# A change to a kernel

A Trainium2 kernel in raw Bass. Each change is traced through the code before it is run; then its result is given, and at the end why.

## The inputs

From the reference program:

~~~python
kernel_name = 'mk_xattn_ffn_d2_seqx_r8_12bbb5'
~~~

The reference program's inputs, by name, type and shape:

~~~text
x: float32 [4, 512, 128]
ctx_1024: float32 [4, 32, 128]
L0_xattn_ln_m_g: float32 [128]
L0_xattn_ln_m_b: float32 [128]
L0_xattn_ln_l_g: float32 [128]
L0_xattn_ln_l_b: float32 [128]
L0_xattn_Wq: float32 [128, 1024]
L0_xattn_Wkv: float32 [128, 2048]
L0_xattn_Wout: float32 [1024, 128]
L0_ffn_router_w: float32 [128, 8]
L0_ffn_router_b: float32 [8]
L0_ffn_w1: float32 [8, 128, 1024]
L0_ffn_w2: float32 [8, 512, 128]
L1_xattn_w_q: float32 [128, 128]
L1_xattn_w_kv: float32 [128, 16]
L1_xattn_w_concat: float32 [128, 128]
L1_ffn_Wr: float32 [128, 8]
L1_ffn_Wg: float32 [8, 128, 256]
L1_ffn_Wu: float32 [8, 128, 256]
L1_ffn_Wd: float32 [8, 256, 128]
~~~

## The kernel

This version passes the check below. Parts that the changes do not touch are left out, as marked.

~~~python
from contextlib import ExitStack
import concourse.bass as bass
from concourse import mybir
F32 = mybir.dt.float32
F32R = mybir.dt.float32r
I32 = mybir.dt.int32
U32 = mybir.dt.uint32
ALU = mybir.AluOpType
ACT = mybir.ActivationFunctionType
AX = mybir.AxisListType
P = 128
BANK = 512
EPS = 1e-5
class Steps:
    def __init__(self, sem, names):
        self.sem, self.names = sem, names
    def at(self, run, name):
        return self.sem, run * len(self.names) + self.names.index(name) + 1
# ... lines 19 to 28 left out
def build(nc, x, ctx, lnm_g, lnm_b, lnl_g, lnl_b, Wq, Wkv, Wout, rw, rb, w1, w2, cq, ckv, cc, Wr, Wg, Wu, Wd, out):
    B, S, D = x.shape
    M = ctx.shape[1]
    INNER = Wq.shape[1]
# ... lines 33 to 38 left out
    DC = D // HC
    TPB = S // P
    NT = B * TPB
# ... lines 42 to 45 left out
    ROW = D + 2
# ... lines 47 to 49 left out
    FIRST = [(0, *(-(-((w + 1) * k * S - E * (P - 1)) // P) - w for k in KNOWN[w][:-1])) for w in range(2)]
# ... lines 51 to 57 left out
    with ExitStack() as stack:
        def sb(name, *shape, dt=F32):
            return stack.enter_context(nc.sbuf_tensor(name, [P, *shape], dt))
        def sem(name):
            return stack.enter_context(nc.semaphore(name))
        X = sb("X", NT, D)
        NRM = sb("NRM", TPB, ROW)
        WC = sb("WC", 4, D)
        WKREP = WC[:, 3, :]
        CTX, CTXN, CT = (WC[:, i, :] for i in range(3))
        STATS = sb("STATS", B, TPB, 6)
        MV = sb("MV", B, TPB, 2)
        RSTD = sb("RSTD", B, TPB)
        NMR = sb("NMR", B, TPB)
        MINUS_HALF = sb("MINUS_HALF", TPB)
        IDENT = sb("IDENT", P)
        ONES = sb("ONES", P)
        GAINS = sb("GAINS", 4)
        GROWS = WC[0:4, 3, :]
        XT = sb("XT", S)
        CTH = sb("CTH", P, dt=F32R)
# ... lines 79 to 85 left out
        OWN_TILE = sb("OWN_TILE", TPB)
# ... lines 87 to 93 left out
        PT = sb("PT", 4, KT, S)
        PTT = PT[:, :, :, :].rearrange("p a k n -> p (a k n)").rearrange("p (r t h n) -> p r t h n", r=2, t=KT, h=2)
        PTC = sb("PTC", 2, 2, S)
        WA = PT[:, 0:2, :, :].rearrange("p a k n -> p (a k n)")[:, 0:3 * INNER]
# ... lines 98 to 118 left out
        NUMBERS = [sb(f"NUMBERS_{w}", LIST_ROWS[i] // P, dt=I32)[:, :] for i, w in enumerate("bd")]
# ... lines 120 to 129 left out
        with ExitStack() as first:
            def sb1(name, *shape):
                return first.enter_context(nc.sbuf_tensor(name, [P, *shape], F32R))
            WH = sb1("WH", 3, INNER)
            WL = sb1("WL", 3, INNER)
            XTH = sb1("XTH", 2, S)
# ... lines 136 to 163 left out
        PSUM = stack.enter_context(nc.psum_tensor("PSUM", [P, 8, BANK], F32))
# ... lines 165 to 172 left out
        NORM2 = [NORMS[B + b].rearrange("p (t n) -> p t n", t=TPB) for b in range(B - 1)] + [NRM[:, :, :]]
# ... lines 174 to 176 left out
        def dram(name, rows, width):
            return nc.dram_tensor(name, [rows, width], F32, kind="Internal").ap()
        LIST = [dram("lists_b", E * N + TILES_B * P, ROW), dram("lists_d", E * N + TILES_D * P, ROW)]
        RES = [dram("results_b", N + LIST_ROWS[0], D), dram("results_d", 2 * N + LIST_ROWS[1], D)]
        x_v = x.rearrange("b (p t) d -> p b t d", p=P)
        out_v = out.rearrange("b (p t) d -> p b t d", p=P)
# ... lines 183 to 189 stand in the diff
        s_x = [sem(f"list_tile_{i}") for i in range(8)]
        s_y = [sem(f"result_rows_{i}") for i in range(8)]
        s_back = [[sem(f"back_b{b}") for b in range(B)], [sem(f"back_d{b}") for b in range(B)]]
        s_stored = sem("stored")
        CONST = Steps(sem("consts"), ["ident0", "ident", "half", "ones", "empty", "numbers", "topt", "minus0", "rows0", "spread0",
                                      "minus1", "minus2", "own", "rows1", "rows", "rows_c0", "rows_c1", "rows_c", "iota2", "iota1",
# ... lines 196 to 202 stand in the diff
        RUN_OF = {name: i for i, name in enumerate(runs)}
        LN = Steps(sem("ln"), ["stats", "aggr"])
        LNP = Steps(sem("ln_pool"), ["eps", "less", "rstd", "bias"])
        s_nrm = sem("normed")
# ... lines 207 to 213 stand in the diff
        TURN_OF = {name: i + 1 for i, name in enumerate(turns)}
        s_tr = sem("lane_turned")
        CTD = Steps(sem("ctx_dve"), ["ct", "low", "raw"])
        s_cth = sem("ctx_high")
        XTD = Steps(sem("features_dve"), ["feat", "low"])
        s_xth = sem("features_high")
        s_wh, s_wl = sem("weights_high"), sem("weights_low")
        s_const_r = sem("rounded_consts")
        s_spread = sem("spread")
        s_kc, s_kch, s_kcf = sem("context_keys"), sem("context_keys_high"), sem("context_keys_kept")
        s_vctx, s_vc = sem("v_ctx"), sem("v_ctx_kept")
        s_vp, s_v = sem("values"), sem("values_kept")
# ... lines 226 to 234 left out
        R0 = ["xf", "logits", "top", "eq", "tie", "first", "hot", "diff", "run0", "run1", "run2", "run3", "place",
              "share", "slotf", "slot", "sum", "rc", "row0", "wt0"]
        R1 = ["logits", "top", "eq", "tie", "first", "hot", "rest", "top2", "eq2", "tie2", "first2", "hot2",
# ... lines 238 to 262 left out
        CPA = [Steps(sem(f"c_act{b}"), ["feat", "q", "toprow", "exp0", "exp1"]) for b in range(B)]
        CPD = [Steps(sem(f"c_dve{b}"), ["top0", "top1", "rec", "normed"]) for b in range(B)]
        s_cadd = sem("c_added")
        TAKES_BANKS = {"values", "context_values", "qk", "top", "max_turn", "scores", "context_scores", "context_sums", "spread", "out", "a_turn", "r0_turn", "r0_logits", "r0_run"}
        ITERATION = (
            "E A B PC CA0 C CA1 O0 ADD CS V qk p0 p1 t0 s0 t1 p2 t2 D s1 t3 p3 t4 P0 P2 s2 s3 rows mt O1 OUT "
# ... lines 269 to 277 left out
        for b in range(B + 1):
            i = b * PAIRS
            if 2 <= b:
                put(i, "A", "r0_slot", b - 2)
                put(i, "D", "r0_send", b - 2)
            if b == B:
                break
            if b + 1 < B:
                put(i, "E", "a_stats", b + 1)
                put(i, "A", "a_rstd", b + 1)
                put(i + 1, "D", "a_out", b + 1)
                put(i + 3, "C", "a_turn", b + 1)
                put(i + 3, "D", "a_split", b + 1)
                for kt in range(KT):
                    put(i + 4 + kt, "V", "values", (b + 1, kt))
            for g in (2 * b - 1, 2 * b):
                if g >= 0:
# ... lines 295 to 300 left out
                    put(k + 2, "ADD", "add", g)
            if b > 0:
                put(i + 4, "E", "r0_stats", b - 1)
                put(i + 4, "A", "r0_rstd", b - 1)
                put(i + 4, "D", "r0_out", b - 1)
                put(i + 5, "D", "r0_turn", b - 1)
                put(i + 6, "B", "r0_logits", b - 1)
                put(i + 6, "C", "r0_top", b - 1)
# ... lines 309 to 316 stand in the diff
                if at[0] == "s":
                    order.append(("scores", (i, int(at[1]))))
                elif at in ("qk", "mt") and i + 1 < ALL:
# ... lines 320 to 325 stand in the diff
                    order.append(("rows", i - 1))
                else:
                    order += beside[i].get(at, [])
        last = 2 * B - 1
        for at in ITERATION:
            order += beside[ALL].get(at, [])
# ... lines 332 to 336 left out
        rest += [("kv", 0), ("kv_kept", 0), ("spread", GROUP * last, 0, 2), ("spread", GROUP * last + 2, 4, 2), ("ex", 0), ("ex", 1),
                 ("ek", 0), ("ek", 1), ("e_tables", 3), ("out", last, 0, 1), ("add", last), ("ew", 0), ("ew", 1), ("eg", 0), ("r0_stats", b),
# ... lines 339 to 345 left out
        for name, a in order:
# ... lines 347 to 359 left out
        SCORED = {step: i + 1 for i, step in enumerate(scored)}
# ... lines 361 to 387 left out
        def tile_banks(which, j):
            if which == 0:
                return (3 if j == 1 else 7, (2, 0)[j % 2], (6, 5)[j % 2]) if j < EARLY[0] else (6 + j % 2, (2, 0)[j % 2], 4 + j % 2)
            return (6, 5)[j] if j < 2 else 7, j % 3, (6, 3)[j % 2], 4 + j % 2
        def fetched(g):
            return s_x[g % 8], 16 * (g // 8 + 1)
# ... lines 394 to 405 stand in the diff
            sp.dma_start(WOUT[:, :, :], Wout.rearrange("(c p) n -> p c n", p=P)).then_inc(ld_wout, 16)
            sp.dma_start(RW[:, 0, :], rw).then_inc(ld_r, 16)
            sp.dma_start(RW[:, 1, :], Wr).then_inc(ld_r, 16)
            sp.dma_start(RB[:, :], rb.rearrange("(a e) -> a e", a=1).broadcast_to([P, E])).then_inc(ld_r, 16)
            sp.wait_ge(*CONST.at(0, "empty"))
            for which in range(2):
# ... lines 412 to 416 left out
            sp.wait_ge(*CTD.at(0, "raw"))
# ... lines 418 to 422 left out
            for which in range(2):
                view = LIST[which].rearrange("(n p) w -> p n w", p=P)
                sp.wait_ge(cleared[which], 64)
                with nc.allow_non_contiguous_dma(reason="one number of each row"):
                    sp.dma_start(view[:, :, D:D + 1], NUMBERS[which].bitcast(F32).unsqueeze(2)).then_inc(cleared[which], 16)
# ... lines 428 to 434 left out
            def gates_of(first, end):
                sp.dma_start(W1G.rearrange("p (e n) -> p e n", e=E)[:, first:end, :],
                             w1[first:end, :, 0:F_B].rearrange("e p n -> p e n")).then_inc(ld_w1, 16)
# ... lines 438 to 441 left out
            for which in range(2):
                FF, n_tiles, before = stage(which)
                for j in range(n_tiles):
# ... lines 445 to 453 left out
                    at = sp.value_load(ROW_OF[0:1, j:j + 1], min_val=0, max_val=E * N + (n_tiles - 1) * P)
                    sp.dma_start(XG[:, (before + j) % RING, :], LIST[which][bass.ds(at, P), :]).then_inc(s_x[(before + j) % 8], 16)
                for g in range(before + n_tiles - 8, before + n_tiles):
# ... lines 457 to 466 left out
                if which == 0:
                    sp.wait_ge(s_dn, TILES_B)
                    for i, w in enumerate((Wg, Wu)):
# ... lines 470 to 474 left out
            for b in range(B):
                sp.wait_ge(s_taken[1], B + b + 1)
                sp.dma_start(out_v[:, b], X[:, b * TPB:(b + 1) * TPB, :]).then_inc(s_stored, 16)
            sp.wait_ge(s_stored, 16 * B)
        def pool_program(pool):
            pool.memset(IDENT[:, :], 0.0).then_inc(CONST.sem, 1)
# ... lines 481 to 483 left out
            pool.memset(MINUS_HALF[:, :], -0.5).then_inc(CONST.sem, 1)
# ... lines 485 to 490 left out
            def constants():
# ... lines 492 to 499 left out
                pool.tensor_tensor(OWN_TILE[:, :], IDENT[:, 0:TPB], IDENT[:, DH:DH + TPB], ALU.add).then_inc(CONST.sem, 1)
# ... lines 501 to 538 left out
            def scale_and_bias(lane, made, normed, run, j, n, twice=False):
                pool.wait_ge(*lane.at(run, "aggr"))
                if run:
                    pool.wait_ge(normed, run)
                if twice:
                    pool.tensor_scalar(RSTD[:, j, 0:n], MV[:, j, 0:n, 1], 1.0 + EPS, EPS * EPS, ALU.mult, ALU.add).then_inc(made.sem, 1)
                else:
                    pool.tensor_scalar(RSTD[:, j, 0:n], MV[:, j, 0:n, 1], EPS, None, ALU.add).then_inc(made.sem, 1)
                pool.tensor_scalar(NMR[:, j, 0:n], MV[:, j, 0:n, 0], -1.0, None, ALU.mult).then_inc(made.sem, 1)
                pool.wait_ge(*made.at(run, "eps"))
                pool.tensor_tensor(RSTD[:, j, 0:n], RSTD[:, j, 0:n], MINUS_HALF[:, 0:n], ALU.pow).then_inc(made.sem, 1)
                pool.wait_ge(*made.at(run, "rstd"))
                pool.tensor_tensor(NMR[:, j, 0:n], NMR[:, j, 0:n], RSTD[:, j, 0:n], ALU.mult).then_inc(made.sem, 1)
            def send(which, b, rows, parts):
                for k, t in parts:
                    pool.indirect_dma_start(
                        LIST[which], bass.IndirectOffsetOnAxis(ap=SLOT[:, b % 2, k, t:t + 1].bitcast(U32), axis=0),
                        rows[k][:, t, :], None).then_inc(s_sent[which][b % 2], 16)
            def scatter(which, j):
                g = stage(which)[2] + j
                pool.wait_ge(s_ysc, g + 1)
# ... lines 560 to 567 stand in the diff
                    scale_and_bias(LN, LNP, s_nrm, RUN_OF["a", a], 0, TPB, twice=True)
                elif name == "r0_rstd":
                    scale_and_bias(LN, LNP, s_nrm, RUN_OF["r0", a], 0, TPB)
                elif name == "r0_send":
                    pool.wait_ge(cleared[0], 80)
                    pool.wait_ge(*RD0.at(a, "wt0"))
                    send(0, a, [NRM], [(0, t) for t in range(TPB)])
                elif name == "scores" and a[1] in ((1, 2, 3) if a[0] < ALL - 1 else (1,)):
# ... lines 576 to 583 left out
                    pool.tensor_tensor(PSUMS[:, i % 2], PTT[:, i % 2, 0] if kt == 1 else PSUMS[:, i % 2], PTT[:, i % 2, kt],
                                       ALU.add).then_inc(s_ps, 1)
# ... lines 586 to 605 left out
                elif name == "kv_spread":
                    pool.wait_ge(*CD.at(0, "mask4"))
                    for b in range(B):
                        pool.tensor_tensor(KBD[:, b, :, :], CMASK4[:, :].unsqueeze(2).broadcast_to([P, 4, M]),
                                           KREP[:, b * M:(b + 1) * M].unsqueeze(1).broadcast_to([P, 4, M]), ALU.mult).then_inc(s_kb, 1)
                        pool.tensor_tensor(VBD[:, b, :].rearrange("p (h d) -> p h d", h=4),
                                           ROWS_F[:, GROUP, 0:4].unsqueeze(2).broadcast_to([P, 4, DC]),
                                           VREP[:, b, :].unsqueeze(1).broadcast_to([P, 4, DC]), ALU.mult).then_inc(s_vb, 1)
# ... lines 614 to 617 left out
            for name, a in order_c:
                if name == "c_scale":
                    scale_and_bias(LNB[a], LNBP[a], s_nrmb[a], 0, a, TPB)
                elif name == "r_scale":
                    scale_and_bias(LNB[a], LNBP[a], s_nrmb[a], 1, a, TPB)
                elif name == "w_split":
# ... lines 624 to 628 left out
                    pool.tensor_tensor(WGUL[:, cols], WGUALL[:, cols], WGUH[:, cols].bitcast(F32), ALU.subtract).then_inc(CMASKS.sem, 1)
# ... lines 630 to 638 left out
        def scalar_program(act):
            def normalise(run, j, src, dst, n, made=LNP, normed=s_nrm):
                act.wait_ge(*made.at(run, "bias"))
                for t in range(n):
                    last = act.activation(dst(t), src(t), ACT.Identity, scale=RSTD[:, j, t:t + 1], bias=NMR[:, j, t:t + 1])
                last.then_inc(normed, 1)
            def x_of(b):
# ... lines 646 to 652 stand in the diff
            def round_context_keys(part):
                act.wait_ge(s_kc, part + 1)
                act.activation(KCH[:, part * GROUP:(part + 1) * GROUP, :].rearrange("p n m -> p (n m)"), PSUM[:, 7 - part, :],
                               ACT.Copy).then_inc(s_kch, 1)
            def keep_weights(j):
                if j in (0, EARLY[0]):
                    act.wait_ge(*(TABLES if j else EARLY_TABLES).at(0, "w_of"))
# ... lines 660 to 664 left out
                act.activation(WS[:, 2 * (j % 2):2 * (j % 2) + 2, :], BIG[:, 0:2, bass.ds(at, BANK)], ACT.Copy).then_inc(s_ws, 1)
            def silu(which, j):
                FF, n_tiles, before = stage(which)
# ... lines 668 to 672 left out
            def round_x(j):
                g = TILES_B + j
                act.wait_ge(s_tx, g + 1)
                act.activation(XGTH[:, g % 3, :], PSUM[:, tile_banks(1, j)[0], 0:P], ACT.Copy).then_inc(s_ws, 1)
            def keep_hidden(j):
                g = TILES_B + j
                act.wait_ge(s_th, j + 1)
                act.activation(HIDT[:, j % 4, 0:F_D], PSUM[:, tile_banks(1, j)[3], 0:F_D], ACT.Copy).then_inc(s_ht, 1)
            def experts(which, first):
                n_tiles = stage(which)[1]
                if which == 0:
                    keep_weights(first)
                    keep_weights(first + 1)
                if which == 1:
                    round_x(first)
                    round_x(first + 1)
                for j in range(first, n_tiles + which):
                    if j < n_tiles:
                        silu(which, j)
                    if which == 1 and j + 2 < n_tiles:
                        round_x(j + 2)
                    if which == 0 and j + 2 < n_tiles:
# ... lines 695 to 705 stand in the diff
                if b >= 2:
# ... lines 707 to 714 stand in the diff
            for name, a, place, banks in order_a:
                if name == "values":
                    b, kt = a
                    act.wait_ge(s_vp, b * KT + kt + 1)
                    if b >= 2:
                        act.wait_ge(s_pv, (b - 1) * PAIRS)
                    act.activation(V[:, b % 2, kt, :].rearrange("p (a n) -> p a n", a=2), PSUM[:, place:place + 2, :],
                                   ACT.Copy).then_inc(s_v, 1)
                elif name == "context_values":
                    act.wait_ge(s_vctx, 1)
                    act.activation(VC[:, :, :, :].rearrange("p (a b) g n -> p a (b g n)", a=2), PSUM[:, place:place + 2, :],
                                   ACT.Copy).then_inc(s_vc, 1)
                elif name == "context_keys":
                    round_context_keys(a)
                elif name == "spread_rounded":
                    act.wait_ge(*CONST.at(0, "spread"))
                    act.activation(SPREAD[:, :, :], SPREAD_F, ACT.Copy).then_inc(s_const_r, 1)
                elif name == "qk":
# ... lines 733 to 735 left out
                    act.activation(QH[:, a % 2, :], PSUM[:, place, :], ACT.Copy).then_inc(s_qkh, 1)
                    act.activation(KH[:, a % 2, :], PSUM[:, place + 1, :], ACT.Copy).then_inc(s_qkh, 1)
                    if a >= GROUP:
                        act.wait_ge(s_sc, context_of(a // GROUP - 1))
                    act.activation(QF[:, a % GROUP, :], PSUM[:, place, :], ACT.Copy).then_inc(s_qkh, 1)
                elif name == "max_turn":
# ... lines 742 to 746 left out
                    for t in range(TPB):
                        last = act.activation(TOPROW[:, a % GROUP, t * P:(t + 1) * P], PSUM[:, place, 0:P], ACT.Copy,
                                              scale=OWN_TILE[:, t:t + 1])
                    last.then_inc(s_toprow, 1)
                elif name == "scores":
# ... lines 752 to 756 left out
                    if i < 2 and kt == 0:
                        act.wait_ge(s_wl, 3)
                    if i == 1 and kt == 0:
                        act.wait_ge(s_const_r, 2)
                    act.activation(PTT[:, i % 2, kt], PSUM[:, place:place + 2, :], ACT.Exp, scale=DH ** -0.5).then_inc(s_exp, 1)
                elif name == "context_scores":
# ... lines 763 to 766 left out
                    act.activation(PTC[:, a % 2], PSUM[:, place:place + 2, :], ACT.Exp, scale=DH ** -0.5).then_inc(s_exp, 1)
                elif name == "pv" and a[1] == KT - 1:
# ... lines 769 to 772 left out
                    act.activation(OT[:, i % OTS, :], PSUM[:, 6, :], ACT.Copy).then_inc(s_ot, 1)
                elif name == "one_over" and a[1] == 0:
# ... lines 775 to 778 left out
                    act.activation(REC[0:64, :], PSUM[0:64, 7, :], ACT.Copy).then_inc(s_half, 1)
                elif name == "one_over" and a[1] == 3:
# ... lines 781 to 784 left out
                    act.activation(RECS[0:64, :], REC[0:64, :], ACT.Copy).then_inc(s_rech, 1)
                elif name == "a_split":
                    split_features(a)
                elif name == "a_out":
                    if a >= 3:
                        act.wait_ge(*rows_done(0, a - 3))
                    act.wait_ge(s_tr, TURN_OF["a", a] - 1)
                    normalise(RUN_OF["a", a], 0, x_of(a), nrm, TPB)
                elif name == "r0_out":
                    if a >= 1:
                        act.wait_ge(*rows_done(0, a - 1))
                    act.wait_ge(s_tr, TURN_OF["r0", a] - 1)
# ... lines 797 to 805 left out
            for name, a in order_c:
                if name == "c_norm":
                    normalise(0, a, x_of(a), lambda t: NORM[a][:, t, 0:D], TPB, LNBP[a], s_nrmb[a])
                elif name == "c_feat":
                    act.wait_ge(*CPP[a].at(0, "turn"))
                    act.activation(FEAT[a], PSUM[:, 6, :], ACT.Copy).then_inc(CPA[a].sem, 1)
                elif name == "c_q":
                    act.wait_ge(*CPP[a].at(0, "q"))
                    act.activation(QT[a], PSUM[:, 6, :], ACT.Copy).then_inc(CPA[a].sem, 1)
                elif name == "c_topturn":
# ... lines 816 to 818 left out
                    act.activation(TOPROWC, PSUM[:, 6, :], ACT.Copy).then_inc(CPA[a].sem, 1)
                elif name == "c_scores":
# ... lines 821 to 823 left out
                    for k in range(2):
                        act.activation(PT[:, 2 + a % 2, 2 * k:2 * k + 2, :], PSUM[:, 2 * k:2 * k + 2, :], ACT.Exp,
                                       scale=DC ** -0.5).then_inc(CPA[a].sem, 1)
                elif name == "r_norm":
                    normalise(1, a, x_of(a), lambda t: NORM[a][:, t, 0:D], TPB, LNBP[a], s_nrmb[a])
                elif name == "r_turn":
                    act.wait_ge(*RP1[a].at(0, "turn"))
                    act.activation(FEAT[a], PSUM[:, 7, :], ACT.Copy).then_inc(RA1[a].sem, 1)
                    act.wait_ge(s_nrmb[a], 2)
                    act.activation(NORM2[a][:, :, 0:D], NORM[a][:, :, 0:D], ACT.Copy)
                    act.wait_ge(s_jp, 1)
                    act.activation(NORM[a][:, :, D].bitcast(I32), TOKEN[:, a * TPB:(a + 1) * TPB], ACT.Copy)
                    act.activation(NORM2[a][:, :, D].bitcast(I32), TOKEN[:, NT + a * TPB:NT + (a + 1) * TPB], ACT.Copy).then_inc(s_copied, 1)
# ... lines 837 to 840 left out
        def vector_program(dve):
            def x_of(b):
                return lambda t: X[:, b * TPB + t, :]
            def features(b, bank):
                dve.wait_ge(s_tr, TURN_OF["a", b])
                dve.wait_ge(s_gk, 1)
                if b > 0:
                    dve.wait_ge(s_xth, b)
                    dve.wait_ge(*XTD.at(b - 1, "low"))
                if b > 2:
                    dve.wait_ge(*RP0.at(b - 3, "logits"))
                dve.tensor_scalar(XT[:, :], PSUM[:, bank, :], GAINS[:, 0:1], GAINS[:, 1:2], ALU.mult, ALU.add).then_inc(XTD.sem, 1)
            def split_features(b):
                k = b % 2
                dve.wait_ge(s_xth, b + 1)
                dve.wait_ge(*XTD.at(b, "feat"))
                dve.tensor_tensor(XTL[:, k, :], XT[:, :], XTH[:, k, :].bitcast(F32), ALU.subtract).then_inc(XTD.sem, 1)
            def mean_and_variance(run, j, src, n, lane=LN, normed=s_nrm):
                if run:
                    dve.wait_ge(normed, run)
                for t in range(n):
                    last = dve.bn_stats(STATS[:, j, t, :], src(t))
                last.then_inc(lane.sem, 1)
                dve.wait_ge(*lane.at(run, "stats"))
# ... lines 865 to 876 stand in the diff
            def keep_context_keys(part):
# ... lines 878 to 896 stand in the diff
                    dve.tensor_reduce(top, vals, AX.X, ALU.max).then_inc(steps.sem, 1)
                    dve.wait_ge(*steps.at(run, names[0]))
                    dve.tensor_tensor(tmp, vals, over_e(top), ALU.is_equal).then_inc(steps.sem, 1)
                else:
                    dve.wait_ge(*steps.at(run, names[1]))
                    dve.wait_ge(*CONST.at(0, "tie"))
                    dve.tensor_tensor(tmp, tmp, TIE[:, :, :], ALU.mult).then_inc(steps.sem, 1)
                    dve.wait_ge(*steps.at(run, names[2]))
                    dve.tensor_reduce(tmp2, tmp, AX.X, ALU.max).then_inc(steps.sem, 1)
                    dve.wait_ge(*steps.at(run, names[3]))
                    dve.tensor_tensor(hot, tmp, over_e(tmp2), ALU.is_equal).then_inc(steps.sem, 1)
            def route(which, step, b, steps, run, rows, bank):
# ... lines 909 to 917 left out
                if step == "logits":
                    dve.wait_ge(*(RP0.at(b, "logits") if which == 0 else RP1[b].at(0, "logits")))
                    if which == 0:
                        dve.wait_ge(ld_r, 48)
                        tell(dve.tensor_tensor(L, by_tile, RBT, ALU.add))
                    else:
                        tell(dve.tensor_copy(L, by_tile))
                elif step == "top":
                    after("logits")
                    first_largest(steps, run, ("top", "eq", "tie", "first"), L, top, hot, tmp, tmp2, 0)
                elif step == "hot":
                    first_largest(steps, run, ("top", "eq", "tie", "first"), L, top, hot, tmp, tmp2, 1)
                elif step == "rest":
                    after("hot")
                    tell(dve.scalar_tensor_tensor(out=L2, in0=hot, scalar=-3.4e38, in1=L, op0=ALU.mult, op1=ALU.add))
# ... lines 933 to 936 left out
                    tell(dve.tensor_tensor(ex, hot, hot2, ALU.add))
                    tell(dve.tensor_tensor(tmp2, top2, top, ALU.subtract))
                elif step == "run":
                    if which == 0:
                        after("hot")
                        tell(dve.tensor_tensor(L2, L, over_e(top), ALU.subtract))
                    else:
                        dve.wait_ge(*RA1[b].at(0, "exp"))
                        tell(dve.tensor_scalar(rc2, sm, 1.0, None, ALU.add))
                        after("den")
                        dve.wait_ge(s_copied, b + 1)
                        tell(dve.reciprocal(rows[0][:, :, D + 1], rc2))
                        after("wt0")
                        tell(dve.tensor_tensor(rows[1][:, :, D + 1], sm, rows[0][:, :, D + 1], ALU.mult))
                    dve.wait_ge(*(RP0.at(b, "count") if which == 0 else RP1[b].at(0, "count")))
                    dve.wait_ge(*CONST.at(0, "run"))
                    for t in range(TPB):
# ... lines 954 to 958 left out
                        tell(dve.tensor_tensor(RUN[:, which, at + 1, :], RUN[:, which, at, :],
                                               PSUM[:, bank, (TPB + t) * E:(TPB + t + 1) * E], ALU.add))
# ... lines 961 to 982 left out
            def add_to_x(b, bank, made, added, before):
# ... lines 984 to 987 left out
                dve.tensor_tensor(xb, xb, PSUM[:, bank, :].rearrange("p (t n) -> p t n", t=TPB), ALU.add).then_inc(added, 1)
            def tables(which, level, part):
                first = FIRST[which][level]
# ... lines 991 to 1066 left out
            def keep_x(which, j):
# ... lines 1068 to 1073 left out
                else:
                    dve.wait_ge(s_ws, g + 1)
                    dve.tensor_tensor(XGTL[:, g % 3, :], PSUM[:, tile_banks(which, j)[0], 0:P], XGTH[:, g % 3, :].bitcast(F32),
                                      ALU.subtract).then_inc(s_xt, 1)
            def gated(which, j):
                FF, n_tiles, before = stage(which)
# ... lines 1080 to 1083 left out
                dve.tensor_tensor(sl, sl, up, ALU.mult).then_inc(s_hid, 1)
            def scaled(which, j):
# ... lines 1086 to 1089 left out
                dve.tensor_scalar(YS[:, g % 8, :], PSUM[:, tile_banks(which, j)[2], 0:D], XG[:, g % RING, D + 1:D + 2], None,
                                  ALU.mult).then_inc(s_ysc, 1)
            def experts(which, first):
                n_tiles = stage(which)[1]
# ... lines 1094 to 1104 left out
            for name, a, place, banks in order_a:
# ... lines 1106 to 1113 left out
                elif name == "qk":
                    dve.wait_ge(s_qkh, 3 * a + 2)
                    dve.tensor_tensor(KL[:, a % 2, :], PSUM[:, place + 1, :], KH[:, a % 2, :].bitcast(F32),
                                      ALU.subtract).then_inc(s_qkl, 1)
                    dve.wait_ge(s_qkh, 3 * a + 3)
                    dve.tensor_tensor(QL[:, a % 2, :], PSUM[:, place, :], QH[:, a % 2, :].bitcast(F32), ALU.subtract).then_inc(s_qkl, 1)
                elif name == "top":
# ... lines 1121 to 1124 left out
                    if c < TPB:
                        dve.tensor_reduce(TOPS[:, c, 0, :], PSUM[:, place:place + 2, :], AX.X, ALU.max).then_inc(s_max, 1)
                    else:
                        dve.tensor_reduce(TOPS[:, :, 1, :].rearrange("p t h -> p h t"),
                                          PSUM[:, place:place + 2, 0:TPB * M].rearrange("p h (t n) -> p h t n", t=TPB),
                                          AX.X, ALU.max).then_inc(s_max, 1)
                elif name == "max_turn":
# ... lines 1132 to 1136 left out
                    dve.tensor_reduce(TOPT[:, :].rearrange("p (h n) -> p n h", h=2)[:, 0:TPB, :],
                                      TOPS[:, :, :, :].rearrange("p t a h -> p t h a"), AX.X, ALU.max).then_inc(s_comb, 1)
                elif name == "one_over":
                    g, c = a
                    cols = slice(c * P, (c + 1) * P)
                    if c == 0:
                        dve.wait_ge(s_half, g + 1)
                        dve.tensor_tensor(REC[0:64, :], REC[0:64, :], PSUM[64:128, 7, :], ALU.add).then_inc(s_sums, 1)
                        dve.wait_ge(s_sums, g + 1)
                    dve.reciprocal(REC[0:64, cols], REC[0:64, cols]).then_inc(s_rec, 1)
                    if c == 3:
# ... lines 1148 to 1151 left out
                        dve.tensor_tensor(RECS[64:128, :], REC[0:64, :], RECS[0:64, :].bitcast(F32), ALU.subtract).then_inc(s_recl, 1)
                elif name == "spread":
# ... lines 1154 to 1156 left out
                    dve.tensor_tensor(ot, ot, PSUM[:, place:place + 2, :], ALU.mult).then_inc(s_on, 1)
                elif name == "context_add":
# ... lines 1159 to 1163 left out
                    dve.tensor_tensor(ot, ot, PSUM[:, sums_at[a]:sums_at[a] + 2, :], ALU.add).then_inc(s_on, 1)
                elif name == "add":
                    add_to_x(a // 2, out_at[a], (s_out, a + 1), s_add, (s_add, a) if a % 2 else None)
                elif name == "a_stats":
                    dve.wait_ge(ld_x[a], 16)
# ... lines 1169 to 1176 left out
                elif name == "r0_turn":
                    dve.wait_ge(s_tr, TURN_OF["r0", a])
                    dve.wait_ge(s_xth, min(a + 3, B))
                    dve.wait_ge(*XTD.at(min(a + 2, B - 1), "low"))
# ... lines 1181 to 1196 left out
                elif name == "kv_copies":
# ... lines 1198 to 1202 left out
                    dve.wait_ge(*CTD.at(0, "raw"))
                    dve.tensor_copy(CTREP[:, :, :, :], CTRAW[:, :].rearrange("p (b k) -> p b k", b=B).unsqueeze(2).broadcast_to(
                        [P, B, 4, M])).then_inc(CD.sem, 1)
                elif name == "kv_kept":
# ... lines 1207 to 1210 left out
                    dve.tensor_reduce(CMASK4[:, :], CMASK[:, :].rearrange("p (c h) -> p h c", c=4), AX.X, ALU.add).then_inc(CD.sem, 1)
            experts(0, EARLY[0])
            def take_back(which, k, b):
# ... lines 1214 to 1219 left out
                dve.tensor_tensor(xb, xb, PT[:, 2 * k, b, :].rearrange("p (t n) -> p t n", t=TPB), ALU.add).then_inc(s_taken[which], 1)
            for name, a in order_c:
# ... lines 1222 to 1225 left out
                elif name == "c_top":
# ... lines 1227 to 1231 left out
                    for k in range(2):
                        dve.tensor_reduce(TOPC[:, :, 2 * k:2 * k + 2, 0:4].rearrange("p t c h -> p c t h"),
                                          PSUM[:, 2 * k:2 * k + 2, :].rearrange("p c (t h n) -> p c t h n", t=TPB, h=4),
                                          AX.X, ALU.max).then_inc(CPD[a].sem, 1)
                elif name == "c_pv":
# ... lines 1237 to 1244 left out
                    dve.tensor_tensor(OC[:, a % 2, :], PSUM[:, 4, :], REC[:, :], ALU.mult).then_inc(CPD[a].sem, 1)
# ... lines 1246 to 1264 left out
        def tensor_program(pe):
            free = {i: None for i in range(8)}
            def claim(*banks):
                for bank in banks:
                    if free[bank]:
                        pe.wait_ge(*free[bank])
# ... lines 1271 to 1289 left out
            def turn_x(which, j):
# ... lines 1291 to 1297 left out
                pe.transpose(PSUM[:, bank, 0:P], XG[:, g % RING, 0:D], IDENT[:, :]).then_inc(s_tx, 1)
                free[bank] = s_xt, g + 1
            def gate_up(which, j):
                FF, n_tiles, before = stage(which)
# ... lines 1302 to 1318 left out
                if j + 1 < n_tiles and j + 1 not in FIRST[which]:
# ... lines 1320 to 1322 left out
            def turn_h(j):
                g = TILES_B + j
                bank = tile_banks(1, j)[3]
                pe.wait_ge(s_hid, g + 1)
                if j < 2:
                    claim(bank)
                for f in range(F_D // P):
                    last = pe.transpose(PSUM[:, bank, f * P:(f + 1) * P], SIL[:, g % 3, f * P:(f + 1) * P], IDENT[:, :])
                last.then_inc(s_th, 1)
                free[bank] = s_ht, j + 1
            def down(which, j):
                FF, n_tiles, before = stage(which)
# ... lines 1335 to 1342 left out
                for f in range(NF):
                    last = pe.matmul(PSUM[:, bank, 0:D], hidden[:, f * P:(f + 1) * P],
                                     weights[:, f * D:][:, bass.ds(column[which][j], D)], start=f == 0, stop=f == NF - 1)
                last.then_inc(s_dn, 1)
                free[bank] = s_ysc, g + 1
            def experts(which, first):
                n_tiles = stage(which)[1]
                turn_x(which, first)
                turn_x(which, first + 1)
                for j in range(first, n_tiles + LAG[which]):
                    if j < n_tiles:
# ... lines 1354 to 1367 stand in the diff
            pe.wait_ge(ld_ctx, 16)
            turned(5, lambda t: CTX, 1, s_tr)
            free[5] = CTD.at(0, "raw")
            def turn_nrm(run, bank, free_by):
                pe.wait_ge(s_nrm, run + 1)
                turned(bank, lambda t: NRM[:, t, 0:D], TPB, s_tr)
                free[bank] = free_by
            def context_keys(part):
                claim(7 - part)
                for pr in range(part * GROUP, (part + 1) * GROUP):
                    c = slice(pr * P, (pr + 1) * P)
# ... lines 1379 to 1394 stand in the diff
                    k = b % 2
                    cols = slice(kt * P, (kt + 1) * P)
                    if kt == 0:
                        pe.wait_ge(*XTD.at(b, "low"))
                        if b == 0:
                            pe.wait_ge(s_wl, 3)
                    for n in range(2):
                        c = slice(n * BANK, (n + 1) * BANK)
                        last = three(PSUM[:, place + n, :], XTH[:, k, cols], XTL[:, k, cols], WH[:, 2, c], WL[:, 2, c])
                    last.then_inc(s_vp, 1)
                    release(mine, (s_v, b * KT + kt + 1))
                elif name == "context_values":
                    for b in range(B):
                        ctx_b = slice(b * M, (b + 1) * M)
                        for step, weights in enumerate((WH, WL)):
                            for p in range(GROUP):
                                last = pe.matmul(
                                    PSUM[p * M:(p + 1) * M, place + b // 2, b % 2 * 2 * P:(b % 2 + 1) * 2 * P].rearrange("p (g n) -> p g n", g=2),
                                    CT[:, ctx_b], weights[:, 2, :].bitcast(F32).rearrange("p (g q n) -> p g q n", g=2, q=GROUP)[:, :, p, :],
# ... lines 1414 to 1416 left out
                elif name == "qk":
                    b, pr = divmod(a, PAIRS)
                    k, c = b % 2, slice(pr * P, (pr + 1) * P)
                    if pr == 0:
                        pe.wait_ge(*XTD.at(b, "low"))
                    if a == 0:
                        pe.wait_ge(s_wl, 2)
                    for w in range(2):
                        last = three(PSUM[:, place + w, :], WH[:, w, c], WL[:, w, c], XTH[:, k, :], XTL[:, k, :])
# ... lines 1426 to 1446 left out
                elif name == "max_turn":
                    pe.wait_ge(s_comb, a + 1)
                    pe.transpose(PSUM[:, place, 0:P], TOPT[:, :], IDENT[:, :]).then_inc(s_topt, 1)
# ... lines 1450 to 1601 left out
            for name, a in order_c:
                if name == "c_feat":
                    pe.wait_ge(s_nrmb[a], 1)
                    turned(6, lambda t: NORM[a][:, t, 0:D], TPB, CPP[a].sem)
                    free[6] = CPA[a].at(0, "feat")
                elif name == "c_q":
                    pe.wait_ge(*CPA[a].at(0, "feat"))
# ... lines 1609 to 1660 left out
                elif name == "r_turn":
                    pe.wait_ge(s_nrmb[a], 2)
                    turned(7, lambda t: NORM[a][:, t, 0:D], TPB, RP1[a].sem)
# ... lines 1664 to 1714 left out
~~~

## The check

Each version is built for the chip and then run in the instruction-level simulator with its race detector on. The run must end, and the outputs must be finite and agree with the reference within bounds. A version can fail by a data race, a semaphore race, a deadlock, NaN or inf, wrong values, a read of memory that it has not written, or a refusal by the build. The simulator fills memory that was never written with NaN and refuses most reads of bytes that still belong to an earlier tile.

## Change 1, to the kernel above

~~~diff
--- before.py
+++ after.py
@@ -183,7 +183,7 @@
         ld_x = [sem(f"ld_x{b}") for b in range(B)]
         ld_ctx, ld_g, ld_wq, ld_wk, ld_wv, ld_wout, ld_r, ld_c = (
             sem(f"ld_{n}") for n in ("ctx", "g", "wq", "wk", "wv", "wout", "r", "c"))
-        s_gt, s_gk = sem("gains_turned"), sem("gains_kept")
+        s_gt, s_gk = sem("gains_turned"), sem("gains_kept_first_normed")
         ld_w1, ld_w2, ld_d1, ld_d2 = (sem(f"ld_{n}") for n in ("w1", "w2", "d1", "d2"))
         cleared = [sem("cleared_b"), sem("cleared_d")]
         s_sent = [[sem(f"rows_{w}{i}") for i in "01"] for w in "bd"]
@@ -196,7 +196,7 @@
                                       "spread1", "spread", "tie", "lower", "incl0", "incl", "run", "next"])
         s_lin = sem("lin")
         s_jp = sem("jp")
-        runs = ["ctx", ("a", 0)]
+        runs = [("a", 0), "ctx"]
         for b in range(B):
             runs += [("a", b + 1)] * (b + 1 < B) + [("r0", b - 1)] * (b > 0)
         runs += [("r0", B - 1)]
@@ -207,7 +207,7 @@
         LNB = [Steps(sem(f"ln_{b}"), ["stats", "aggr"]) for b in range(B)]
         LNBP = [Steps(sem(f"ln_pool_{b}"), ["eps", "less", "rstd", "bias"]) for b in range(B)]
         s_nrmb = [sem(f"normed_{b}") for b in range(B)]
-        turns = ["ctx", "raw", ("a", 0)]
+        turns = [("a", 0), "ctx", "raw"]
         for b in range(B):
             turns += [("a", b + 1)] * (b + 1 < B) + [("r0", b - 1)] * (b > 0)
         turns += [("r0", B - 1)]
@@ -309,8 +309,8 @@
                 put(i + 7, "A", "r0_hot", b - 1)
                 put(i + 7, "D", "r0_run", b - 1)
         first_top = [("top", (0, c)) for c in range(TOPS_OF)]
-        order = [("qk", 0), ("context_keys", 1)] + first_top[0:2] + [("values", (0, 0))] + first_top[2:4] + [("values", (0, 1))]
-        order += first_top[4:] + [("max_turn", 0), ("context_kept", 1), ("counters", 0)]
+        order = [("qk", 0), ("context_keys", 0)] + first_top[0:2] + [("values", (0, 0))] + first_top[2:]
+        order += [("context_kept", 0), ("values", (0, 1)), ("max_turn", 0), ("counters", 0)]
         instead = [[("values", (0, 2))], [], [("values", (0, 3))], [("context_values", 0), ("spread_rounded", 0)]]
         for i in range(ALL):
             for at in ITERATION:
@@ -320,6 +320,8 @@
                     order.append(("qk" if at == "qk" else "max_turn", i + 1))
                 elif at[0] == "t" and i + 1 < ALL:
                     order.append(("top", (i + 1, int(at[1]))))
+                    if i == 0 and at == "t0":
+                        order += [("context_keys", 1), ("context_kept", 1)]
                 elif at[0] == "p":
                     order += [("pv", (i - 1, int(at[1])))] if i else instead[int(at[1])]
                 elif at == "rows" and i and i % 2 == 0:
@@ -394,12 +396,10 @@
         def scattered(g):
             return s_y[g % 8], 16 * (g // 8 + 1)
         def sync_program(sp):
+            sp.dma_start(X[:, 0:TPB, :], x_v[:, 0]).then_inc(ld_x[0], 16)
             sp.dma_start(CTX, ctx.rearrange("b m d -> (b m) d")).then_inc(ld_ctx, 16)
-            sp.dma_start(X[:, 0:TPB, :], x_v[:, 0]).then_inc(ld_x[0], 16)
+            sp.dma_start(WA[:, 0:INNER], Wq).then_inc(ld_wq, 16)
             sp.dma_start(WA[:, INNER:2 * INNER], Wkv[:, 0:INNER]).then_inc(ld_wk, 16)
-            for i, v in enumerate((lnl_g, lnl_b, lnm_g, lnm_b)):
-                sp.dma_start(GROWS[i:i + 1, :], v.rearrange("(a d) -> a d", a=1)).then_inc(ld_g, 16)
-            sp.dma_start(WA[:, 0:INNER], Wq).then_inc(ld_wq, 16)
             sp.dma_start(WA[:, 2 * INNER:3 * INNER], Wkv[:, INNER:2 * INNER]).then_inc(ld_wv, 16)
             for b in range(1, B):
                 sp.dma_start(X[:, b * TPB:(b + 1) * TPB, :], x_v[:, b]).then_inc(ld_x[b], 16)
@@ -560,8 +560,14 @@
                 pool.indirect_dma_start(
                     RES[which], bass.IndirectOffsetOnAxis(ap=XG[:, g % RING, D:D + 1].bitcast(U32), axis=0),
                     YS[:, g % 8, :], None).then_inc(s_y[g % 8], 16)
-            scale_and_bias(LN, LNP, s_nrm, RUN_OF["ctx"], 1, 1)
-            scale_and_bias(LN, LNP, s_nrm, RUN_OF["a", 0], 0, TPB, twice=True)
+            pool.wait_ge(*LN.at(RUN_OF["a", 0], "aggr"))
+            pool.tensor_scalar(RSTD[:, 0, 0:TPB], MV[:, 0, 0:TPB, 1], 1.0 + EPS, EPS * EPS, ALU.mult, ALU.add).then_inc(LNP.sem, 2)
+            pool.wait_ge(*LNP.at(RUN_OF["a", 0], "less"))
+            pool.tensor_tensor(RSTD[:, 0, 0:TPB], RSTD[:, 0, 0:TPB], MINUS_HALF[:, 0:TPB], ALU.pow).then_inc(LNP.sem, 2)
+            pool.wait_ge(*LN.at(RUN_OF["ctx"], "aggr"))
+            pool.tensor_scalar(RSTD[:, 1, 0:1], MV[:, 1, 0:1, 1], EPS, None, ALU.add).then_inc(LNP.sem, 2)
+            pool.wait_ge(*LNP.at(RUN_OF["ctx"], "less"))
+            pool.tensor_tensor(RSTD[:, 1, 0:1], RSTD[:, 1, 0:1], MINUS_HALF[:, 0:1], ALU.pow).then_inc(LNP.sem, 2)
             constants()
             for name, a, place, banks in order_a:
                 if name == "a_rstd":
@@ -646,7 +652,8 @@
                 return lambda t: X[:, b * TPB + t, :]
             def nrm(t):
                 return NRM[:, t, 0:D]
-            normalise(RUN_OF["ctx"], 1, lambda t: CTX, lambda t: CTXN, 1)
+            for i, v in enumerate((lnl_g, lnl_b, lnm_g, lnm_b)):
+                act.dma_start(GROWS[i:i + 1, :], v.rearrange("(a d) -> a d", a=1)).then_inc(ld_g, 16)
             def round_weights(w, ld):
                 act.wait_ge(ld, 16)
                 act.activation(WH[:, w, :], WA[:, w * INNER:(w + 1) * INNER], ACT.Copy).then_inc(s_wh, 1)
@@ -695,11 +702,8 @@
                         keep_weights(j + 2)
                     if which == 1 and j > first:
                         keep_hidden(j - 1)
+            round_weights(0, ld_wq)
             round_weights(1, ld_wk)
-            act.wait_ge(*CTD.at(0, "ct"))
-            act.activation(CTH[:, :], CT, ACT.Copy).then_inc(s_cth, 1)
-            round_weights(0, ld_wq)
-            normalise(RUN_OF["a", 0], 0, x_of(0), nrm, TPB)
             def split_features(b):
                 k = b % 2
                 act.wait_ge(*XTD.at(b, "feat"))
@@ -707,8 +711,9 @@
                     act.wait_ge(s_qk, (b - 1) * PAIRS)
                     act.wait_ge(s_vp, (b - 1) * KT)
                 act.activation(XTH[:, k, :], XT[:, :], ACT.Copy).then_inc(s_xth, 1)
-            round_context_keys(0)
             split_features(0)
+            act.wait_ge(*CTD.at(0, "ct"))
+            act.activation(CTH[:, :], CT, ACT.Copy).then_inc(s_cth, 1)
             round_weights(2, ld_wv)
             act.wait_ge(*CONST.at(0, "minus2"))
             act.activation(MINUS[:, :], MINUS_F, ACT.Copy).then_inc(s_const_r, 1)
@@ -865,12 +870,29 @@
                 for t in range(n):
                     last = dve.bn_aggr(MV[:, j, t, :], STATS[:, j, t, :])
                 last.then_inc(lane.sem, 1)
+            dve.wait_ge(ld_x[0], 16)
+            for t in range(TPB):
+                last = dve.bn_stats(STATS[:, 0, t, :], X[:, t, :])
+            last.then_inc(LN.sem, 1)
+            dve.wait_ge(*LN.at(RUN_OF["a", 0], "stats"))
+            for t in range(TPB):
+                last = dve.bn_aggr(MV[:, 0, t, :], STATS[:, 0, t, :])
+            last.then_inc(LN.sem, 1)
             dve.wait_ge(ld_ctx, 16)
-            mean_and_variance(RUN_OF["ctx"], 1, lambda t: CTX, 1)
-            dve.wait_ge(ld_x[0], 16)
-            mean_and_variance(RUN_OF["a", 0], 0, x_of(0), TPB)
+            dve.bn_stats(STATS[:, 1, 0, :], CTX).then_inc(LN.sem, 1)
+            dve.wait_ge(*LN.at(RUN_OF["ctx"], "stats"))
+            dve.bn_aggr(MV[:, 1, 0, :], STATS[:, 1, 0, :]).then_inc(LN.sem, 1)
             dve.wait_ge(s_gt, 1)
             dve.tensor_copy(GAINS[:, :], PSUM[:, 4, 0:4]).then_inc(s_gk, 1)
+            def less_mean(dst, src, j, t):
+                return dve.tensor_scalar(dst, src, MV[:, j, t, 0:1], RSTD[:, j, t:t + 1], ALU.subtract, ALU.mult)
+            dve.wait_ge(*LN.at(RUN_OF["a", 0], "aggr"))
+            dve.wait_ge(*LNP.at(RUN_OF["a", 0], "bias"))
+            for t in range(TPB):
+                less_mean(NRM[:, t, 0:D], X[:, t, :], 0, t).then_inc(s_gk if t < TPB - 1 else s_nrm, 1)
+            dve.wait_ge(*LN.at(RUN_OF["ctx"], "aggr"))
+            dve.wait_ge(*LNP.at(RUN_OF["ctx"], "bias"))
+            less_mean(CTXN, CTX, 1, 0).then_inc(s_nrm, 1)
             def rest_of_weights(w, nth):
                 dve.wait_ge(s_wh, nth)
                 dve.tensor_tensor(WL[:, w, :], WA[:, w * INNER:(w + 1) * INNER], WH[:, w, :].bitcast(F32), ALU.subtract).then_inc(s_wl, 1)
@@ -878,19 +900,18 @@
                 dve.wait_ge(s_kch, part + 1)
                 dve.tensor_copy(KCF[:, part * GROUP:(part + 1) * GROUP, :].rearrange("p n m -> p (n m)"),
                                 PSUM[:, 7 - part, :]).then_inc(s_kcf, 1)
+            rest_of_weights(0, 1)
+            features(0, 6)
             dve.wait_ge(s_tr, TURN_OF["ctx"])
             dve.wait_ge(s_gk, 1)
             dve.tensor_scalar(CT, PSUM[:, 7, 0:P], GAINS[:, 2:3], GAINS[:, 3:4], ALU.mult, ALU.add).then_inc(CTD.sem, 1)
-            rest_of_weights(1, 1)
+            split_features(0)
+            rest_of_weights(1, 2)
             dve.wait_ge(s_cth, 1)
             dve.wait_ge(*CTD.at(0, "ct"))
             dve.tensor_tensor(CTL[:, :], CT, CTH[:, :].bitcast(F32), ALU.subtract).then_inc(CTD.sem, 1)
-            rest_of_weights(0, 2)
             dve.wait_ge(s_tr, TURN_OF["raw"])
             dve.tensor_copy(CTRAW[:, :], PSUM[:, 5, 0:P]).then_inc(CTD.sem, 1)
-            features(0, 6)
-            keep_context_keys(0)
-            split_features(0)
             rest_of_weights(2, 3)
             def first_largest(steps, run, names, vals, top, hot, tmp, tmp2, part):
                 if part == 0:
@@ -1354,14 +1375,19 @@
                         gate_up(which, j)
                     if j + 2 < n_tiles:
                         turn_x(which, j + 2)
+                    if which == 1 and first < j <= n_tiles:
+                        turn_h(j - 1)
                     if j >= first + LAG[which]:
                         down(which, j - LAG[which])
-                    if which == 1 and first < j <= n_tiles:
-                        turn_h(j - 1)
             pe.wait_ge(*CONST.at(0, "ident"))
             pe.wait_ge(ld_g, 64)
             pe.transpose(PSUM[:, 4, 0:4], GROWS, IDENT[0:4, 0:4]).then_inc(s_gt, 1)
             free[4] = s_gk, 1
+            for t in range(TPB):
+                pe.wait_ge(*((s_gk, t + 2) if t < TPB - 1 else (s_nrm, 1)))
+                last = pe.transpose(PSUM[:, 6, t * P:(t + 1) * P], NRM[:, t, 0:D], IDENT[:, :])
+            last.then_inc(s_tr, 1)
+            free[6] = XTD.at(0, "feat")
             pe.wait_ge(s_nrm, RUN_OF["ctx"] + 1)
             turned(7, lambda t: CTXN, 1, s_tr)
             free[7] = CTD.at(0, "ct")
@@ -1379,16 +1405,14 @@
                     last = three(PSUM[:, 7 - part, pr % GROUP * P:(pr % GROUP + 1) * P], WH[:, 1, c], WL[:, 1, c], CTH[:, :], CTL[:, :])
                 last.then_inc(s_kc, 1)
                 free[7 - part] = s_kcf, part + 1
-            pe.wait_ge(s_cth, 1)
-            pe.wait_ge(*CTD.at(0, "low"))
-            pe.wait_ge(s_wl, 1)
-            context_keys(0)
-            turn_nrm(RUN_OF["a", 0], 6, XTD.at(0, "feat"))
             for name, a, place, banks in order_a:
                 mine = range(place, place + banks)
                 if name in TAKES_BANKS:
                     claim(*mine)
                 if name == "context_keys":
+                    if a == 0:
+                        pe.wait_ge(s_cth, 1)
+                        pe.wait_ge(*CTD.at(0, "low"))
                     context_keys(a)
                 elif name == "values":
                     b, kt = a
~~~

### Trace

1. Hunks in order.
   - `s_gk` gets a new name string.
   - `runs` and `turns` put `("a", 0)` before `ctx` (`turns`: then `raw`).
   - `order` starts with `context_keys` 0 (bank 7) after `qk` 0. `context_kept` 0 follows all first tops. Part 1 (bank 6) moves to iteration 0 after `t0`.
   - Sync loads X, CTX, Wq, Wk, Wv. The four gain rows move to the scalar queue (`ld_g`).
   - Pool writes RSTD with `LNP` increments of 2 and no NMR for the first two runs.
   - Scalar drops both first normalisations. It rounds w0, w1, features, CTH, w2.
   - Vector writes NRM and CTXN through `less_mean`, counting on `s_gk` and `s_nrm`, and reorders its prologue.
   - Tensor: `turn_h` goes before `down`. The x turns into bank 6 come first. `context_keys(0)` moves into the list.

2. Counts of `LN`. Run a0 is 0: stats 1, aggr 2. Run ctx is 1: stats 3, aggr 4. Vector increments in that order. Each `bn_aggr` waits for its stats, and `less_mean` waits for aggr before reading MV as a pointer scalar. The Trainium skill's VectorE page says a pointer read of what the engine's instruction just before wrote, with no semaphore between the two, is stale; here the wait is present.

3. Counts of `LNP`, four names. a0: the scalar op adds 2, meeting "less" = 2, and the pow adds 2, meeting "bias" = 4. ctx: 6 and 8. The next run, a1 = 2, has eps = 9, and the sem stands at 8. Is an increment of 2 legal? The Trainium skill's overview states increments of 1 for compute semaphores, which leaves some doubt about the build. Nothing printed shows a refusal, and arithmetic on the count is sound. This remains a residual risk.

4. Values. `(x - mean) * rstd` equals the old scale and bias form. The operands are fp32, SBUF, [P,1] pointers of one dtype. a0 keeps `1.0 + EPS, EPS * EPS`; ctx keeps `EPS`. NMR is no longer written for runs 0 and 1. Does anyone read it? Both `normalise` calls of these runs are removed, and later runs write NMR before their own "bias".

5. `s_gk`, with TPB = 4 (bank 512 holds four 128-column turns). The GAINS copy makes 1, t = 0, 1, 2 make 2, 3, 4, and t = 3 makes `s_nrm` 1. Tensor waits `(s_gk, t + 2)` = 2, 3, 4, then `(s_nrm, 1)`. All increments come from one in-order engine, so `s_gk >= 1` still means GAINS. ctx makes `s_nrm` 2, the wait of the CTXN turn (`RUN_OF["ctx"] + 1` = 2). Scalar adds 3 only after run 2's bias, which follows `normed >= 2` on vector and pool. No increment is ambiguous.

6. WAR on the removed route. Run 2 rewrites STATS, MV and RSTD column 0 after `s_nrm >= 2`, which the last `less_mean` raises; the a0 readers are earlier in that queue. NRM is overwritten by `a_out` 1 after `s_tr >= TURN_OF["a",1] - 1` = 3, so the four turns are over. `s_tr`: x 1, CTXN 2, raw 3, matching features, CT and CTRAW.

7. Bank 6. The x turns write it with no earlier user. `features(0, 6)` reads after `s_tr >= 1`, and `free[6]` is feat, so `context_keys(1)` claims behind that. Bank 7: `free[7]` is ct, claimed by `context_keys(0)`. Scalar rounds, then vector copies after `s_kch`, so the two readers do not meet. Bank 4 holds the gains; only vector reads it.

8. Weights. `s_wh`: w0 1, w1 2, w2 3. Vector calls `(0,1)`, `(1,2)`, `(2,3)`. `s_wl` 2 means w0 and w1, which `qk` 0 waits for. `context_keys(0)` formerly waited `s_wl` 1; it now stands behind `qk` 0's wait of 2, so WL[1] is written. It waits `s_cth` and "low" itself. Values wait for 3. The PT overwrite of WA still waits `s_wl` 3.

9. Prologue cycle? Scalar: w0, w1, XTH after feat, CTH after ct. Vector: WL0, XT (feat), CT (ct), then waits `s_xth` 1, WL1, `s_cth`, low, raw. Tensor: gains, x, ctx, raw, none of which needs anything later. Scalar's XTH needs feat only. Every wait is met by something earlier. CTD still counts ct, low, raw as 1, 2, 3.

10. Gain rows on the scalar queue: GROWS is written by four copies, 64 in all, and tensor waits 64. The later write into WC slot 3, `WKREP`, stands behind CTD "raw", and raw follows the gains transpose. Moving the queue drops no wait.

11. List order. The context top (0,4) now comes before `context_kept` 0. If tensor's top read KCF or waited `s_kcf`, vector would sit in top (0,4)'s reduce while the copy stood behind it: a cycle. The deciding tensor lines are left out. The printed facts: KCH is an F32R-style rounded copy like QH/KH, QF and KCF are full copies, and QF's reuse waits on `s_sc` at `context_of`, so QF belongs to context scores. A top from QH and KCH needs only `s_kch`, which scalar raises before the tops. KCH would have no evident reader otherwise. The suspicion is not supported.

12. `context_keys` 1 in iteration 0: `pv` uses bank 6 only from iteration 1, and `instead` puts values there in iteration 0. KCH part 1 serves pairs from GROUP on, and iteration 0 turns to pair 1. Scalar's and vector's list entries come in the same order, and `s_kc`, `s_kch`, `s_kcf` count 1 then 2. `counters` takes no bank: it is not in `TAKES_BANKS`.

13. `turn_h(j-1)` before `down(j-LAG)`. `turn_h` claims only for j < 2, so was its reuse of bank 4 + j%2 covered by down's wait? Take `turn_h(4)`: it reuses the bank of tile 2, read by `keep_hidden(2)`. Scalar's loop runs silu(3), keep_hidden(2), silu(4). `pe.wait_ge(s_hid, g + 1)` for tile 4 needs gated(4), which multiplies silu(4)'s result; its wait is left out but must exist. ScalarE's queue is strict FIFO and keep_hidden(2) stands ahead of silu(4), so the bank has been read. This cover does not depend on `down`.

14. HIDT ring of 4: `keep_hidden(j-1)` overwrites tile j-5. Before `turn_h(j-1)`, tensor has now issued `down(j-1-LAG)`; for a lag of 2 to 4 that is at or past j-5. `LAG` is not shown; the old order needs at least 2. `turn_h(j-1)` needs gated(j-1), which needs nothing of `down(j-LAG)` in a loop of like order. At j = n_tiles, `turn_h(n_tiles-1)` still runs and down follows.

15. Weighing. No printed line shows a race, cycle or wrong count. The riskiest new access is the first normalisation on vector with the split `s_gk`/`s_nrm` signalling; the waits `(s_gk, t + 2)` and `(s_nrm, 1)` close it. What remains is a deadlock if the context top needs KCF, and the increment of 2. The forecast is a pass.

Verdict before the run: it passes the check (chance of passing: 77 in 100).

### Result

The version passed the check. It also gave the right result on a Trainium2 chip.

## Why change 1 passed

A near version failed with a data race:

~~~text
PsumBankConflict: PSUM bank conflict (core 0): DVE READ(PSUM) and the earlier Activation READ(PSUM) both use PSUM bank 6, partitions 0-31, and nothing orders them: the earlier instruction is Activation instruction #7 and engine DVE is only synchronized with Activation instructions through #5.
Prior Instruction I-2125 : ACT Activation wait:S[gains_kept_first_normed]>=1 out=[dt.float32r@XTH_set:[[1024, 128], [1, 512]]] in=[dt.float32@PSUM_set+3072:[[4096, 128], [1, 512]], dt.float32@GAINS_set+1:[[4, 128], [1, 1]], dt.float32@GAINS_set:[[4, 128], [1, 1]], 0] func=ActivationFunctionType.Identity  update:S[features_high]++1
[cut]
~~~

From that version to this one:

~~~diff
--- before.py
+++ after.py
@@ -705,9 +705,4 @@
             round_weights(0, ld_wq)
             round_weights(1, ld_wk)
-            act.wait_ge(s_tr, TURN_OF["a", 0])
-            act.wait_ge(s_gk, 1)
-            act.activation(XTH[:, 0, :], PSUM[:, 6, :], ACT.Identity, scale=GAINS[:, 0:1], bias=GAINS[:, 1:2]).then_inc(s_xth, 1)
-            act.wait_ge(*CTD.at(0, "ct"))
-            act.activation(CTH[:, :], CT, ACT.Copy).then_inc(s_cth, 1)
             def split_features(b):
                 k = b % 2
@@ -717,4 +712,7 @@
                     act.wait_ge(s_vp, (b - 1) * KT)
                 act.activation(XTH[:, k, :], XT[:, :], ACT.Copy).then_inc(s_xth, 1)
+            split_features(0)
+            act.wait_ge(*CTD.at(0, "ct"))
+            act.activation(CTH[:, :], CT, ACT.Copy).then_inc(s_cth, 1)
             round_weights(2, ld_wv)
             act.wait_ge(*CONST.at(0, "minus2"))
~~~

Two engines could easily have read PSUM bank 6 together. Tensor turns the normalised x tiles of batch 0 there, and `features(0, 6)` on vector reads it after `s_tr` and `s_gk`.

The near version let scalar read the same bank under the same two waits: `act.activation(XTH[:, 0, :], PSUM[:, 6, :], ACT.Identity, scale=GAINS[:, 0:1], bias=GAINS[:, 1:2])`. I-2125 in the message is that line: it waits on `gains_kept_first_normed` and updates `features_high`. The message does not print the DVE instruction; it is likely the `tensor_scalar` in `features`. Neither read waited for the other.

The PSUM page gives the rule: two engines on one bank and quadrant collide, read against read included. The message applies it.

In this version scalar calls `split_features(0)`, which waits `act.wait_ge(*XTD.at(b, "feat"))` and reads `XT` in SBUF. Vector is then the only reader of that bank-6 content. The later `context_keys` 1 claims the bank behind `free[6] = XTD.at(0, "feat")`.

The new normalisation also holds: tensor waits `s_gk` 2, 3, 4 and `s_nrm` 1, all raised by vector.

The trace in hindsight. The forecast was right. Steps 7 and 9 come nearest to the cause: step 7 has `features(0, 6)` read bank 6 after `s_tr`, and step 9 has scalar's XTH need only feat. Neither asks whether scalar also reads bank 6, and step 15 names the `s_gk`/`s_nrm` split as the riskiest place instead.

The pass, in the simulator and on the chip, settles step 3's doubt about `LNP` increments of 2 for this kernel. It also rules out step 11's suspected cycle over `s_kcf`. Step 11 rested on left-out tensor lines, step 13 on the unprinted wait in `gated`, and step 14 on the unprinted `LAG`.

To carry over. When a change moves or reorders the reads of a PSUM bank across scalar and vector, list every reader of the bank and check that a semaphore orders each pair on different engines that shares a quadrant, since two such reads collide even when both wait properly for the producer.
